# A change to a kernel

A Trainium2 kernel in raw Bass. Each change is traced through the code before it is run; then its result is given, and at the end why.

## The inputs

From the reference program:

~~~python
kernel_name = 'mk_gnn_resnorm_d4_gnn_r32_c984d5'
~~~

The reference program's inputs, by name, type and shape:

~~~text
x: float32 [3125, 32]
src: int32 [100000]
dst: int32 [100000]
edge_type_86: int32 [100000]
L0_gnn_weight: float32 [16, 32, 32]
L0_gnn_w_comp: float32 [86, 16]
L0_gnn_self_loop_weight: float32 [32, 32]
L0_gnn_A1_w: float32 [32, 32]
L0_gnn_A1_b: float32 [32]
L0_gnn_A2_w: float32 [32, 32]
L0_gnn_A2_b: float32 [32]
L0_gnn_rel_emb: float32 [86, 32]
L2_gnn_attn_w: float32 [64]
~~~

## The kernel

This version passes the check below. Parts that the changes do not touch are left out, as marked.

~~~python
from contextlib import ExitStack
from math import sqrt
import concourse.bass as bass
from concourse import mybir
F32, I32 = mybir.dt.float32, mybir.dt.int32
BF16, F16, FP8, U8 = mybir.dt.bfloat16, mybir.dt.float16, mybir.dt.float8e4, mybir.dt.uint8
ALU, ACT, AX = mybir.AluOpType, mybir.ActivationFunctionType, mybir.AxisListType
P = 128
NODES, FEAT = 3125, 32
BLOCKS = -(-NODES // P)
NODES_PAD = BLOCKS * P
EDGES = 100000
TILES = -(-EDGES // P)
RELS, BASES = 86, 16
ROW = 64
BANK = 512
CHUNKS = [(c, min(BANK, NODES - c)) for c in range(0, NODES, BANK)]
PER_BANK = BANK // ROW
STEPS, ALPHA = 10, 0.1
SLOPE, EPS = 0.01, 1e-5
# ... lines 21 to 23 left out
GROUP = 16
GROUPS = -(-NODES // GROUP)
# ... lines 26 to 31 left out
SPAN = PART * GROUP
COLS = GROUPS * GROUP
ADJ_COLS = BLOCKS * P
# ... lines 35 to 40 left out
NOWHERE = NODES_PAD - 1
assert NOWHERE >= (GROUPS + AHEAD) * GROUP
ROWS_BY_SCALAR = 3
PAIRS = BLOCKS * GROUP
assert TURNS * UNROLL == GROUPS and PAIRS <= BANK and WINDOW % RUN == 0
MIXES = BASES + 1
REL_COLS = FEAT + BASES
MIXES_AT_ONCE = 4
MIX_STEPS = -(-MIXES // MIXES_AT_ONCE)
DST_AT = 96
SIDE = DST_AT + GROUP
ADJ_MAX = 16
PARTS = 2 * FEAT + 1
PART_SCALE = 128.0
# ... lines 55 to 60 stand in the diff
ROWS_GATHERED = {P_REL: 3, P_SUM: 1, P_MAX: 2, P_SOFT: 2, P_OUTDEG: 0, P_PROP: 1}
SUM_COLS = {P_REL: FEAT, P_SUM: FEAT + 1, P_SOFT: FEAT + 1, P_OUTDEG: 1, P_PROP: FEAT}
def rows_of(b):
    return min(P, NODES - b * P)
class Chain:
    def __init__(self, eng, sem):
        self.eng, self.sem, self.count, self.loops = eng, sem, 0, []
    def value(self):
        total = self.count
        for var, per_turn, _, _ in self.loops:
            total = var * per_turn + total
        return total
    def link(self, instruction):
        self.step(instruction)
        self.wait()
# ... lines 76 to 82 left out
    def leave(self):
        _, per_turn, turns, start = self.loops.pop()
        assert self.count - start == per_turn, (self.count - start, per_turn)
        self.count = start + turns * per_turn
class Carver:
    def __init__(self, whole, words):
        self.whole, self.words, self.at = whole, words, 0
    def cut(self, cols, dt=F32, n=P, n0=0):
        size = {F32: 4, I32: 4, BF16: 2, F16: 2, FP8: 1}[dt]
        words = -(-cols * size // 4)
        ap = self.whole[n0:n0 + n, self.at:self.at + words]
        self.at += words
        assert self.at <= self.words, (self.at, self.words)
        return (ap if dt == F32 else ap.bitcast(dt))[:, 0:cols]
def gnn(nc, x_pad, edges, weight, w_comp, w_comp_t, self_loop, a1_t, a2_t, rel_emb, attn_w, out):
    ctx = ExitStack()
    with ctx:
        def sb(name, shape, dt=F32):
            return ctx.enter_context(nc.sbuf_tensor(name, shape, dt))
        def sem(name):
            return ctx.enter_context(nc.semaphore(name))
# ... lines 104 to 110 left out
        agg = sb("agg", [P, BLOCKS, FEAT + 1])
        work = sb("work", [P, BLOCKS, FEAT])
        stat = sb("stat", [P, 4, BLOCKS])
        src_norm = sb("src_norm", [P, BLOCKS])
        dst_norm = sb("dst_norm", [P, BLOCKS])
        aggT_parts = sb("aggT", [FEAT + 1, SPAN + COLS])
        aggT = aggT_parts[:, SPAN:SPAN + COLS]
# ... lines 118 to 121 left out
        attn = sb("attn", [P, 2 * FEAT])
        mix = sb("mix", [P, MIXES, FEAT])
        rel_side = sb("rel_side", [DST_AT, REL_COLS])
        ident = sb("ident", [P, P])
        ident_bf = sb("ident_bf", [P, P], BF16)
        ones = sb("ones", [P, P])
        eps = sb("eps", [P, 1])
        pair_no = sb("pair_no", [P, PAIRS], F16)
# ... lines 130 to 134 left out
        flag_parts = sb("flag_parts", [P, 4])
        ADJ_WORDS = -(-BLOCKS * ADJ_COLS // 4)
        adj_words = sb("adj_words", [P, ADJ_WORDS])
        adj = adj_words[:, :].bitcast(FP8)[:, 0:BLOCKS * ADJ_COLS].rearrange("p (b n) -> p b n", b=BLOCKS)
        adj_bytes = adj_words[:, :].bitcast(U8)[:, 0:BLOCKS * ADJ_COLS].rearrange("p (b n) -> p b n", b=BLOCKS)
        old = Carver(adj_words, ADJ_WORDS)
        node_no, hot, top_g = old.cut(NODES), old.cut(NODES), old.cut(NODES)
        rel_row, prod_g = old.cut(REL_ROW), old.cut(FEAT * FEAT).rearrange("p (o i) -> p o i", o=FEAT)
        last_row = old.cut(BLOCKS * ROW).rearrange("p (b c) -> p b c", b=BLOCKS)
        lastT = old.cut(NODES_PAD, n=FEAT)
# ... lines 145 to 147 left out
        zeros = old.cut(BANK)
# ... lines 149 to 151 left out
        ARENA = 21650
        arena = sb("arena", [P, ARENA])
        prep = Carver(arena, ARENA)
        xT = prep.cut(NODES_PAD, n=FEAT + 1)
        checked = prep.cut(PER_ROW * EDGE_COLS, I32, n=ROWS_CHECKED).rearrange("p (e c) -> p e c", c=EDGE_COLS)
        unsorted = prep.cut(PER_ROW, n=ROWS_CHECKED)
        run_last = prep.cut(RUNS, n=ROWS_CHECKED)
        below = prep.cut(WINDOWS * RUNS, n=ROWS_CHECKED).rearrange("p (g r) -> p g r", r=RUNS)
        runs_below = prep.cut(WINDOWS + 1, n=ROWS_CHECKED)
        q_parts = prep.cut(BLOCKS * 3 * FEAT, BF16).rearrange("p (b j f) -> p b j f", b=BLOCKS, j=3)
# ... lines 162 to 167 stand in the diff
        def per_slot(groups=UNROLL, dt=F32):
            return sweep.cut(groups * SLOTS, dt).rearrange("p (u k) -> p u k", u=groups)
        block_of, row_of, inside = per_slot(PART, I32), per_slot(PART, I32), per_slot(PART)
        dst_off, pair_of, row_f, rel_f, score, weight_e = [per_slot() for _ in range(6)]
        coeff = sweep.cut(UNROLL * SLOTS * MIXES).rearrange("p (u k m) -> p u k m", u=UNROLL, k=SLOTS)
# ... lines 173 to 182 left out
        turn_fp8 = sweep.cut(2 * BLOCKS * SPAN, FP8)
        turn_adj = turn_fp8.rearrange("p (h b n) -> p h b n", h=2, b=BLOCKS)
        turn_bytes = turn_fp8.bitcast(U8).rearrange("p (h b n) -> p h b n", h=2, b=BLOCKS)
        square_sums = sweep.cut(GROUPS + 1)
        COUNTS, TURNED, FETCHED, MIXED, MOVED = [bank * BANK for bank in (0, 2, 4, 5, 7)]
        dense = Carver(arena, ARENA)
        parts = dense.cut(2 * BLOCKS * (PARTS + 1), F16).rearrange("p (s b c) -> p s b c", s=2, b=BLOCKS)
        restart = dense.cut(BLOCKS * FEAT).rearrange("p (b f) -> p b f", b=BLOCKS)
# ... lines 191 to 211 stand in the diff
            return ps[0:n, at:at + cols]
        def ps_blocks(cols, b0, b1, n=P):
            return ps[0:n, b0 * ROW:b1 * ROW].rearrange("p (b c) -> p b c", c=ROW)[:, :, 0:cols]
        RUNS_AT = 7 * BANK
        def sum_at(n, k):
            return k * BANK if n == 0 else (SET + (n - 1) % SUM_BANKS) * BANK + k * SUM_AT
# ... lines 218 to 242 left out
        sweep_steps, scalar_turns = sem("sweep_steps"), sem("scalar_turns")
        flags_counted, flags_summed = sem("flags_counted"), sem("flags_summed")
        dense_steps = sem("dense_steps")
        layer_sums, layer_nodes, layer_copied = sem("layer_sums"), sem("layer_nodes"), sem("layer_copied")
        d_root_in, d_root_out = sem("d_root_in"), sem("d_root_out")
# ... lines 248 to 259 stand in the diff
        embedding_in = sem("embedding_in")
        relations_out = sem("relations_out")
        table_ready = [sem(f"table_ready_{p}") for p in range(6)]
        table_stored = sem("table_stored")
# ... lines 264 to 279 left out
        nth_sum = {p: n + 1 for n, p in enumerate(summed)}
# ... lines 281 to 292 left out
        def _(sp):
# ... lines 294 to 367 left out
        def _(pool):
# ... lines 369 to 434 left out
        def _(pe):
            pe.wait_ge(inputs_loaded, 16 * LOADS)
            pe.wait_ge(constants_made, CONSTANTS)
            for b in range(BLOCKS):
                mm = nc.tensor.matmul(ps[0:FEAT, b * P:(b + 1) * P], x[:, b, :], ident[:], start=True, stop=True)
                if b % 4 == 3 or b == BLOCKS - 1:
                    mm.then_inc(xT_out, 1)
            pe.wait_ge(cleared, 2)
            for b in range(BLOCKS):
                if b % 4 == 0:
                    pe.wait_ge(xT_ready, b // 4 + 1)
                mm = nc.tensor.matmul(ps_block(b, 2 * FEAT), xT[:, b * P:(b + 1) * P], a12[:], start=True, stop=True)
                if b % PER_BANK == PER_BANK - 1 or b == BLOCKS - 1:
                    mm.then_inc(projected, 1)
# ... lines 449 to 451 left out
            def run_sweep():
                for s, n in ((pairs_used, 2), (mixed_used, UNROLL), (per_edge_out, UNROLL), (moved_out, 1)):
                    pe.sem_inc(s, n)
                def transpose_side(i, u):
                    pe.wait_ge(side_hot_ready, i * UNROLL + (u + 1))
                    pe.wait_ge(side_hotT_copied, i * UNROLL + (u + 1))
                    for k in range(SLOTS):
                        mm = nc.tensor.matmul(ps[0:SIDE, TURNED + k * P:TURNED + (k + 1) * P],
                                              side_hot[:, u % UNROLL, k, :], ident_bf[:], start=True, stop=True)
                    mm.then_inc(side_hotT_out, 1)
                def fetch_per_edge(i, u):
# ... lines 463 to 467 left out
                    for k in range(SLOTS):
                        for j in range(3):
                            mm = nc.tensor.matmul(ps[:, FETCHED + k * REL_COLS:FETCHED + (k + 1) * REL_COLS],
                                                  side_hotT[:, u % 2, k * P:(k + 1) * P], side[:, s, j, :],
                                                  start=(j == 0), stop=(j == 2))
                    mm.then_inc(per_edge_out, 1)
                def count_pairs(i, u):
# ... lines 475 to 478 left out
                    for k in range(SLOTS):
                        mm = nc.tensor.matmul(ps[:, at:at + PAIRS], row_hot[:, u % 2, k, :], pair_hot[:, u % 2, k, :],
                                              start=(k == 0), stop=(k == SLOTS - 1))
                    mm.then_inc(pairs_used, 1)
                def sum_mixed(i, u):
# ... lines 484 to 486 left out
                    for k in range(SLOTS):
                        q = k % 4
                        mm = nc.tensor.matmul(ps[q * FEAT:(q + 1) * FEAT, at:at + GROUP * MIXES],
                                              xp[:, u % PART, k, 0:FEAT], mixed[:, u % 2, k].rearrange("p d m -> p (d m)"),
                                              start=(k < 4), stop=(k + 4 >= SLOTS), tile_position=(0, q * FEAT))
                    mm.then_inc(mixed_used, 1)
                def times_bases(i, h, mixes):
# ... lines 494 to 496 left out
                    for m in mixes:
                        mm = nc.tensor.matmul(ps[0:FEAT, MOVED:MOVED + SPAN], mix[:, m, :], sumsT[:, at:at + SPAN, m],
                                              start=(m == 0), stop=(m == MIXES - 1))
                    if m == MIXES - 1:
                        mm.then_inc(moved_out, 1)
# ... lines 502 to 517 left out
                nc.tensor.matmul(ps[:, 0:1], ones[:], flag_parts[:, 0:1], start=True, stop=True)\
                  .then_inc(flags_summed, 1)
            def run_dense():
                def to_nodes(cols, nth):
                    for b in range(BLOCKS):
                        if b % 4 == 0:
                            pe.wait_ge(layer_copied, (nth - 1) * len(CHUNKS) + b // 4 + 1)
                        mm = nc.tensor.matmul(ps_block(b, cols, rows_of(b)), aggT[0:cols, b * P:b * P + rows_of(b)],
                                              ident[0:cols, 0:cols], start=True, stop=True)
                    mm.then_inc(layer_nodes, 1)
                def neighbour_sum(before, half, cols):
                    for n in range(SETS):
                        blocks = range(n * SET, min((n + 1) * SET, BLOCKS))
                        if n > SUM_BANKS:
                            pe.wait_ge(set_read, before + (n - SUM_BANKS + 1))
                            pe.sem_inc(tensor_turns, 1)
                        spans = [(0, EARLY), (EARLY, BLOCKS)] if n == 0 else [(0, BLOCKS)]
                        for first, last in spans:
                            for j in blocks:
                                at = sum_at(n, j % SET)
                                for b in range(first, last):
                                    if n == 0 and j == 0 and b % SET == 0:
                                        pe.wait_ge(parts_ready, before + (b // SET + 1))
                                        pe.sem_inc(tensor_turns, 1)
                                    mm = nc.tensor.matmul(ps[:, at:at + cols], adj[:, b, j * P:(j + 1) * P],
                                                          parts[:, half, b, 0:cols],
                                                          start=(b == 0), stop=(b == BLOCKS - 1))
# ... lines 545 to 575 stand in the diff
            def run_general():
                for c in range(FEAT * FEAT // BANK):
                    mm = nc.tensor.matmul(ps[0:RELS, c * BANK:(c + 1) * BANK], wc[:], wb[:, c * BANK:(c + 1) * BANK],
                                          start=True, stop=True)
                mm.then_inc(relations_out, 1)
                pe.sem_inc(tile_done, 1)
                def edge_sums(p, tile):
                    cols = SUM_COLS[p]
                    for c, w in CHUNKS:
                        nc.tensor.matmul(ps[0:cols, c:c + w], zeros[:, 0:cols], zeros[:, 0:w], start=True, stop=False)
                    with pe.Fori(0, TILES) as t:
                        pe.wait_ge(tile_ready, t + tile + 1)
                        for c, w in CHUNKS:
                            mm = nc.tensor.matmul(ps[0:cols, c:c + w], val[:, 0:cols], hot[:, c:c + w],
                                                  start=False, stop=False)
                        mm.then_inc(tile_done, 1)
                    for c, w in CHUNKS:
                        mm = nc.tensor.matmul(ps[0:cols, c:c + w], zeros[:, 0:cols], zeros[:, 0:w], start=False, stop=True)
                    mm.then_inc(sums_out, 1)
                def to_nodes(p, nth):
                    pe.wait_ge(sums_copied, nth)
                    cols = SUM_COLS[p]
                    for b in range(BLOCKS):
                        mm = nc.tensor.matmul(ps_block(b, cols, rows_of(b)), aggT[0:cols, b * P:b * P + rows_of(b)],
                                              ident[0:cols, 0:cols], start=True, stop=True)
                    mm.then_inc(nodes_out, 1)
                def top_to_nodes(nth):
                    pe.wait_ge(top_ready, nth)
                    for b in range(BLOCKS):
                        n = rows_of(b)
                        mm = nc.tensor.matmul(ps[0:n, b * P:(b + 1) * P], top_g[:, b * P:b * P + n], ident[:],
                                              start=True, stop=True)
                    mm.then_inc(top_out, 1)
                for p in range(P_PROP):
# ... lines 610 to 613 left out
                    if p == P_REL:
# ... lines 615 to 617 left out
                        for b in range(BLOCKS):
                            mm = nc.tensor.matmul(ps[0:FEAT, b * P:(b + 1) * P], last_row[:, b, 0:FEAT], ident[:],
                                                  start=True, stop=True)
                        mm.then_inc(lastT_out, 1)
                        pe.wait_ge(lastT_ready, 1)
                        for b in range(BLOCKS):
                            mm = nc.tensor.matmul(ps_block(b, FEAT), lastT[:, b * P:(b + 1) * P], sl[:],
                                                  start=True, stop=True)
                        mm.then_inc(current_out, 1)
# ... lines 627 to 634 left out
        def _(act):
# ... lines 636 to 638 left out
            for nth, c in enumerate(range(0, NODES_PAD, BANK)):
                w = min(BANK, NODES_PAD - c)
                act.wait_ge(xT_out, nth + 1)
                a.copy(xT[0:FEAT, c:c + w], ps[0:FEAT, c:c + w]).then_inc(xT_ready, 1)
            for nth, b in enumerate(range(0, BLOCKS, PER_BANK)):
                e = min(b + PER_BANK, BLOCKS)
                act.wait_ge(projected, nth + 1)
# ... lines 646 to 649 left out
            def run_sweep():
# ... lines 651 to 653 left out
                def make_rows(i, u):
# ... lines 655 to 658 left out
                    for k in range(ROWS_BY_SCALAR):
                        last = a.activation(row_hot[:, h, k, :], row_no[:], ACT.Square, bias=row_f[:, s, k:k + 1],
                                            scale=-1.0)
# ... lines 662 to 664 left out
                    a.activation(hot_rows, hot_rows, ACT.Relu, bias=1.0, scale=-1.0).then_inc(row_hot_ready, 1)
                def copy_side(i, u):
                    act.wait_ge(side_hotT_out, i * UNROLL + (u + 1))
                    act.wait_ge(per_edge_out, i * UNROLL + (u + UNROLL - 1))
                    a.copy(side_hotT[:, u % 2, :], ps[0:SIDE, TURNED:TURNED + WINDOW]).then_inc(side_hotT_copied, 1)
                def copy_per_edge(i, u):
                    act.wait_ge(per_edge_out, i * UNROLL + (u + UNROLL + 1))
                    act.wait_ge(mixed_ready, i * UNROLL + max(u, 1))
                    a.copy(per_edge[:, u % 2].rearrange("p k c -> p (k c)"),
                           ps[:, FETCHED:FETCHED + SLOTS * REL_COLS]).then_inc(per_edge_copied, 1)
                def copy_adj(i, u):
# ... lines 676 to 685 left out
                    a.activation(turn_adj[:, s // PART, :, d0:d0 + GROUP],
                                 ps[:, at:at + PAIRS].rearrange("p (b d) -> p b d", d=GROUP), ACT.Copy,
                                 saturate=False).then_inc(adj_copied, 1)
                def copy_sums(i, u):
# ... lines 690 to 693 left out
                    a.copy(sumsT[:, u * GROUP:(u + 1) * GROUP, :].rearrange("p d m -> p (d m)"),
                           ps[:, at:at + GROUP * MIXES]).then_inc(sumsT_copied, 1)
                def move_adj(i, h):
                    act.wait_ge(adj_copied, i * UNROLL + (h * PART + PART + 2))
                    act.sem_inc(scalar_turns, 1)
                    a.activation(adj_bytes[:, :, bass.ds(i * (2 * SPAN) + h * SPAN, SPAN)], turn_bytes[:, h],
                                 ACT.Copy).then_inc(adj_moved, 1)
                def move_sums(i, h):
                    act.wait_ge(moved_out, i * 2 + (h + 3))
                    act.sem_inc(scalar_turns, 1)
                    a.copy(aggT_parts[0:FEAT, bass.ds(i * (2 * SPAN) + (h + 1) * SPAN, SPAN)],
                           ps[0:FEAT, MOVED:MOVED + SPAN])\
# ... lines 706 to 712 left out
                with act.Fori(0, TURNS) as i:
                    for u in range(UNROLL):
                        act.wait_ge(score_ready, i * UNROLL + (UNROLL + u + 1))
                        a.activation(weight_e[:, u, :], score[:, u, :], ACT.Tanh, scale=1.0 / sqrt(FEAT))\
# ... lines 717 to 726 left out
                move_sums(TURNS, -1)
            def run_dense():
                def root(nth):
                    act.wait_ge(d_root_in, nth)
                    a.activation(stat[:, 2, :], stat[:, 1, :], ACT.Sqrt, bias=eps[:], scale=1.0 / FEAT)\
# ... lines 732 to 759 stand in the diff
                    act.wait_ge(score_out, t + 1)
                    nc.scalar.activation(score_g[:, 1:2], score_g[:, 0:1], ACT.Tanh, scale=1.0 / sqrt(FEAT))\
                       .then_inc(weight_out, 1)
                for n in (1, 2):
                    act.wait_ge(root_in, n)
                    nc.scalar.activation(stat[:, 2, :], stat[:, 1, :], ACT.Sqrt, bias=eps[:], scale=1.0 / FEAT)\
                       .then_inc(root_out, 1)
                with act.Fori(0, TILES) as t:
                    act.wait_ge(score_out, t + (TILES + 1))
                    nc.scalar.activation(score_g[:, 1:2], score_g[:, 0:1], ACT.Exp).then_inc(weight_out, 1)
                act.wait_ge(root_in, 3)
                nc.scalar.activation(stat[:, 2, :], stat[:, 1, :], ACT.Sqrt, bias=eps[:], scale=1.0 / FEAT)\
# ... lines 772 to 776 left out
                nc.scalar.activation(stat[:, 2, :], stat[:, 1, :], ACT.Sqrt, bias=eps[:], scale=1.0 / FEAT)\
# ... lines 778 to 780 left out
        def _(dve):
# ... lines 782 to 784 left out
            def spread(per_node, cols):
                return per_node.unsqueeze(2).to_broadcast([P, BLOCKS, cols])
            def norm_start(link):
                link(v.tensor_reduce(stat[:, 0, :], x[:], AX.X, ALU.add))
                link(v.tensor_scalar(stat[:, 0, :], stat[:, 0, :], -1.0 / FEAT, None, ALU.mult))
                link(v.tensor_tensor(x[:], x[:], spread(stat[:, 0, :], FEAT), ALU.add))
                link(v.tensor_tensor(work[:], x[:], x[:], ALU.mult))
                link(v.tensor_reduce(stat[:, 1, :], work[:], AX.X, ALU.add))
            def norm_end(link):
                link(v.reciprocal(stat[:, 3, :], stat[:, 2, :]))
                link(v.tensor_tensor(x[:], x[:], spread(stat[:, 3, :], FEAT), ALU.mult))
            def split(link, whole, rest, to):
                link(v.tensor_copy(to[0], whole))
                link(v.tensor_tensor(rest, whole, to[0], ALU.subtract))
                link(v.tensor_copy(to[1], rest))
                link(v.tensor_tensor(to[2], rest, to[1], ALU.subtract))
            v.memset(rel_side[:], 0.0).then_inc(cleared, 1)
            for tile, value in ((agg, 0.0), (eps, EPS), (stat, 0.0), (ones, 1.0), (flag_parts, 0.0)):
# ... lines 803 to 807 left out
            link(v.tensor_tensor(unsorted, checked[:, :, 1], checked[:, :, 3], ALU.is_gt))
            link(v.tensor_reduce(runs_below[:, WINDOWS:WINDOWS + 1], unsorted, AX.X, ALU.add))
            link(v.tensor_copy(run_last, checked.rearrange("p (r e) c -> p r (e c)", e=RUN)
                               [:, :, (RUN - 1) * EDGE_COLS + 1]))
            n = [ROWS_CHECKED, WINDOWS, RUNS]
            link(v.tensor_tensor(below, run_last.unsqueeze(1).to_broadcast(n),
# ... lines 814 to 819 stand in the diff
            dve.sem_inc(parts_split, 1)
            dve.wait_ge(side_loaded, 32)
            split(link, rel_side[:], split_rest[0:DST_AT, 0:REL_COLS], [rel_parts[:, j, :] for j in range(3)])
            dve.wait_ge(runs_summed, 1)
            link(v.tensor_copy(found[:, 0:WINDOWS + 1], ps[0:1, RUNS_AT:RUNS_AT + WINDOWS + 1]))
            link(v.tensor_scalar(window_at[0:1, 0:WINDOWS], found[:, 0:WINDOWS], float(RUN), None, ALU.mult))
            link(v.tensor_tensor(flag_parts[0:1, 1:2], found[:, 1:2], found[:, 0:1], ALU.subtract))
            span = unsorted[0:1, 0:GROUPS]
            link(v.tensor_tensor(span, found[:, 1:GROUPS + 1], found[:, 0:GROUPS], ALU.subtract))
# ... lines 829 to 834 stand in the diff
            dve.wait_ge(parts_stored, 32)
            dve.wait_ge(rows_stored, 16)
            dve.sem_inc(flag_ready, 1)
            def run_sweep():
# ... lines 839 to 841 left out
                link(v.tensor_copy(side[0:DST_AT], rel_parts.unsqueeze(1).to_broadcast([DST_AT, UNROLL, 3, REL_COLS])))
# ... lines 843 to 848 left out
                def decode(i, h):
# ... lines 850 to 858 left out
                    step(v.tensor_tensor(off, dst, first_dst[:, bass.ds(i * UNROLL + h * PART, PART)].unsqueeze(2)
                                         .to_broadcast([P, PART, SLOTS]), ALU.subtract))
                    chain.wait()
                    step(v.tensor_copy(row_f[:, own, :], row_of))
                    step(v.tensor_scalar(hot, off, 0.0, None, ALU.is_ge))
# ... lines 864 to 866 left out
                    step(v.scalar_tensor_tensor(out=pair, in0=block_of, scalar=float(GROUP), in1=off,
                                                op0=ALU.mult, op1=ALU.add))
# ... lines 869 to 892 left out
                def score_edges(i, u):
# ... lines 894 to 896 left out
                    v.tensor_reduce(score[:, u, :], product, AX.X, ALU.add).then_inc(score_ready, 1)
                def make_mixed(i, u):
# ... lines 899 to 905 left out
                    v.tensor_tensor(mixed[:, u % 2], side_hot[:, u, :, DST_AT:SIDE].unsqueeze(3).to_broadcast(n),
                                    coeff[:, u].unsqueeze(2).to_broadcast(n), ALU.mult).then_inc(mixed_ready, 1)
# ... lines 908 to 929 left out
                link(v.tensor_reduce(flag_parts[:, 1:2], square_sums, AX.X, ALU.max))
                link(v.tensor_scalar(flag_parts[:, 0:1], flag_parts[:, 1:2], float(ADJ_MAX ** 2), None, ALU.is_gt))
                dve.sem_inc(flags_counted, 1)
                dve.wait_ge(flags_summed, 1)
                link(v.tensor_scalar(flag_parts[0:1, 3:4], ps[0:1, 0:1], 1.0, None, ALU.min))
                link(v.tensor_copy(flags[0:1, 1:2], flag_parts[0:1, 3:4]))
            def run_dense():
                chain = Chain(dve, dense_steps)
                link = chain.link
                def layer_norm(nth):
                    norm_start(link)
                    dve.sem_inc(d_root_in, 1)
                    dve.wait_ge(d_root_out, nth)
                    norm_end(link)
                def to_agg(cols, nth):
                    dve.wait_ge(layer_nodes, nth)
                    for b in range(0, BLOCKS - 1, PER_BANK):
                        link(v.tensor_copy(agg[:, b:b + PER_BANK, 0:cols], ps_blocks(cols, b, b + PER_BANK)))
                    n = rows_of(BLOCKS - 1)
                    link(v.tensor_copy(agg[0:n, BLOCKS - 1:BLOCKS, 0:cols], ps_blocks(cols, BLOCKS - 1, BLOCKS, n)))
                def chunk_blocks(c):
                    b0 = CHUNKS[c][0] // P
                    return b0, min(b0 + 4, BLOCKS), P if c + 1 < len(CHUNKS) else rows_of(BLOCKS - 1)
                def set_blocks(n):
                    return n * SET, min((n + 1) * SET, BLOCKS)
                def summed(n, cols):
                    b0, b1 = set_blocks(n)
                    to_next = BANK if n == 0 else SUM_AT
                    blocks = ps[:, sum_at(n, 0):sum_at(n, 0) + SET * to_next].rearrange("p (k c) -> p k c", c=to_next)
                    return blocks[:, 0:b1 - b0, cols]
                def both_parts(n):
                    return summed(n, slice(0, 2 * FEAT)).rearrange("p k (h f) -> p k f h", h=2)
                HIGH, LOW, COUNT = slice(0, FEAT), slice(FEAT, 2 * FEAT), slice(2 * FEAT, PARTS)
                dve.sem_inc(layer_copied, len(CHUNKS))
                link(v.memset(parts[:, 1, :, COUNT], 1.0))
                to_agg(FEAT, 1)
                link(v.tensor_scalar(work[:], agg[:, :, 0:FEAT], 0.0, None, ALU.max))
                link(v.tensor_tensor(x[:], x[:], work[:], ALU.add))
                layer_norm(1)
                for n in range(SETS):
                    b0, b1 = set_blocks(n)
                    link(v.tensor_scalar(parts[:, 1, b0:b1, HIGH], x[:, b0:b1, :], PART_SCALE, None, ALU.mult))
                    link(v.scalar_tensor_tensor(out=parts[:, 1, b0:b1, LOW], in0=x[:, b0:b1, :], scalar=PART_SCALE,
                                                in1=parts[:, 1, b0:b1, HIGH], op0=ALU.mult, op1=ALU.subtract))
                    dve.sem_inc(parts_ready, 1)
                for n in range(SETS):
                    b0, b1 = set_blocks(n)
                    dve.wait_ge(set_summed, n + 1)
                    link(v.tensor_reduce(work[:, b0:b1, :], both_parts(n), AX.X, ALU.add))
                    link(v.tensor_scalar(dst_norm[:, b0:b1].unsqueeze(2), summed(n, COUNT), 1.0, None, ALU.max))
                    dve.sem_inc(set_read, 1)
                    link(v.scalar_tensor_tensor(out=x[:, b0:b1, :], in0=work[:, b0:b1, :], scalar=1.0 / PART_SCALE,
                                                in1=x[:, b0:b1, :], op0=ALU.mult, op1=ALU.add))
                layer_norm(2)
                def own_scores(half, to):
# ... lines 985 to 1058 stand in the diff
                    b0, b1 = set_blocks(n)
                    link(v.tensor_copy(parts[:, half, b0:b1, HIGH], work[:, b0:b1, :]))
                    link(v.tensor_tensor(parts[:, half, b0:b1, LOW], work[:, b0:b1, :], parts[:, half, b0:b1, HIGH],
                                         ALU.subtract))
# ... lines 1063 to 1065 left out
                def propagate(before, half):
                    for n in range(SETS):
                        b0, b1 = set_blocks(n)
                        new = work[:, b0:b1, :]
                        dve.wait_ge(set_summed, before + (n + 1))
                        link(v.tensor_reduce(new, both_parts(n), AX.X, ALU.add))
                        dve.sem_inc(set_read, 1)
                        link(v.tensor_tensor(new, new, keep[:, b0:b1].unsqueeze(2).to_broadcast([P, b1 - b0, FEAT]),
                                             ALU.mult))
                        link(v.tensor_tensor(new, new, restart[:, b0:b1, :], ALU.add))
# ... lines 1076 to 1081 left out
                link(v.tensor_tensor(work[:], work[:], spread(unscale, FEAT), ALU.mult))
                link(v.tensor_tensor(x[:], x[:], work[:], ALU.add))
                layer_norm(5)
                dve.sem_inc(result_ready, 1)
            def run_general():
                chain = Chain(dve, general_steps)
                link = chain.link
                def layer_norm(_, roots):
                    norm_start(link)
                    dve.sem_inc(root_in, 1)
                    dve.wait_ge(root_out, roots)
                    norm_end(link)
                def sums_to_nodes(p, nth):
                    cols = SUM_COLS[p]
                    dve.wait_ge(sums_out, nth)
# ... lines 1097 to 1099 left out
                    dve.wait_ge(nodes_out, nth)
# ... lines 1101 to 1106 left out
                def top_to_nodes(nth):
                    dve.sem_inc(top_ready, 1)
                    dve.wait_ge(top_out, nth)
# ... lines 1110 to 1304 left out
~~~

## The check

Each version is built for the chip and then run in the instruction-level simulator with its race detector on. The run must end, and the outputs must be finite and agree with the reference within bounds. A version can fail by a data race, a semaphore race, a deadlock, NaN or inf, wrong values, a read of memory that it has not written, or a refusal by the build. The simulator fills memory that was never written with NaN and refuses most reads of bytes that still belong to an earlier tile.

## Change 1, to the kernel above

~~~diff
--- before.py
+++ after.py
@@ -55,6 +55,11 @@
 SET = 4
 SETS = -(-BLOCKS // SET)
 SUM_AT = 72
+SOFT = FEAT + 1
+SOFT_SCALE = 8192.0
+SOFT_PER_BANK = 7
+MASKS = 4
+SRC_NORM_MAX, DST_NORM_MAX = 0.945, 100.0
 SUM_BANKS = 8 - SET
 EARLY = 5 * SET
 P_REL, P_SUM, P_MAX, P_SOFT, P_OUTDEG, P_PROP = range(6)
@@ -162,6 +167,7 @@
         rel_parts = prep.cut(3 * REL_COLS, BF16, n=DST_AT).rearrange("p (j c) -> p j c", j=3)
         split_rest = prep.cut(BLOCKS * FEAT)
         found = prep.cut(WINDOWS + 1, n=1)
+        norm_parts = prep.cut(2 * FEAT + 4, n=1)
         sweep = Carver(arena, ARENA)
         side = sweep.cut(UNROLL * 3 * REL_COLS, BF16, n=SIDE).rearrange("p (u j c) -> p u j c", u=UNROLL, j=3)
         window = sweep.cut(UNROLL * SLOTS * EDGE_COLS, I32).rearrange("p (u k c) -> p u k c", u=UNROLL, k=SLOTS)
@@ -191,21 +197,19 @@
         keep, unscale = dense.cut(BLOCKS), dense.cut(BLOCKS)
         counted = dense.cut(NODES, BF16)
         src_count = dense.cut(BLOCKS)
-        s_src, s_src_small, s_dst, s_max, level = [dense.cut(BLOCKS) for _ in range(5)]
+        s_src, s_dst, least, level, top = [dense.cut(BLOCKS) for _ in range(5)]
+        by_src = dense.cut(2 * BLOCKS).rearrange("p (e b) -> p e b", e=2)
+        by_dst = dense.cut(2 * BLOCKS).rearrange("p (e b) -> p e b", e=2)
         spread_of = dense.cut(4)
-        keep_at = dense.at
-        row1, row2 = dense.cut(NODES), dense.cut(NODES)
-        shared_at = dense.at
-        diag1, diag2 = dense.cut(NODES_PAD), dense.cut(NODES_PAD)
-        dense.at = keep_at
-        top = dense.cut(NODES)
-        dense.at = shared_at
-        PIECES = [(0, 2 * BANK), (2 * BANK, 2 * BANK), (4 * BANK, NODES - 4 * BANK)]
-        EXP_BUFFERS = 4
-        exps = dense.cut(EXP_BUFFERS * 2 * PIECES[-1][1]).rearrange("p (s e c) -> p s e c", s=EXP_BUFFERS, e=2)
-        def exp_pieces():
-            for n in range(BLOCKS * len(PIECES)):
-                yield (n, n % EXP_BUFFERS, n // len(PIECES)) + PIECES[n % len(PIECES)]
+        score_row = dense.cut(NODES_PAD)
+        zero_row = dense.cut(SOFT_PER_BANK * 2 * SOFT, F16)
+        scaled = dense.cut(2 * BLOCKS * SOFT).rearrange("p (e b c) -> p e b c", e=2, b=BLOCKS)
+        soft_parts = dense.cut(BLOCKS * 4 * SOFT, F16).rearrange("p (b h e c) -> p b h e c", b=BLOCKS, h=2, e=2)
+        minus_small = dense.cut(BLOCKS * 2 * SOFT, F16).rearrange("p (b h c) -> p b h c", b=BLOCKS, h=2)
+        above = dense.cut(MASKS * NODES_PAD, FP8).rearrange("p (m n) -> p m n", m=MASKS)
+        soft_sums = dense.cut(2 * BLOCKS * SOFT).rearrange("p (e b c) -> p e b c", e=2, b=BLOCKS)
+        def soft_at(j):
+            return (4 + j // SOFT_PER_BANK) * BANK + j % SOFT_PER_BANK * 2 * SOFT
         ps = ctx.enter_context(nc.psum_tensor("ps", [P, 8 * BANK], F32))
         def ps_block(b, cols, n=P, first_bank=0):
             at = first_bank * BANK + b * ROW
@@ -248,12 +252,11 @@
         parts_ready, set_summed, set_read = sem("parts_ready"), sem("set_summed"), sem("set_read")
         degree_out = sem("degree_out")
         range_in, range_out = sem("range_in"), sem("range_out")
-        d_top_ready, d_top_out = sem("d_top_ready"), sem("d_top_out")
-        level_ready, diag1_ready, diag2_ready = sem("level_ready"), sem("diag1_ready"), sem("diag2_ready")
-        row1_out, row2_out = sem("row1_out"), sem("row2_out")
-        row1_copied, row2_copied = sem("row1_copied"), sem("row2_copied")
-        larger_ready = sem("larger_ready")
-        exps_ready, soft_ready, soft_used = sem("exps_ready"), sem("soft_ready"), sem("soft_used")
+        s_dst_ready, score_row_out, score_row_copied = sem("s_dst_ready"), sem("score_row_out"), sem("score_row_copied")
+        arguments_ready, factors_ready = sem("arguments_ready"), sem("factors_ready")
+        scaled_ready, high_ready = sem("scaled_ready"), sem("high_ready")
+        soft_parts_ready = sem("soft_parts_ready")
+        above_ready, above_used, soft_summed = sem("above_ready"), sem("above_used"), sem("soft_summed")
         general_steps = sem("general_steps")
         turns, vector_turns = sem("turns"), sem("vector_turns")
         general_made = sem("general_made")
@@ -545,31 +548,34 @@
                         mm.then_inc(set_summed, 1)
                 to_nodes(FEAT, 1)
                 neighbour_sum(0, 1, PARTS)
-                pe.wait_ge(d_top_ready, 1)
+                pe.wait_ge(s_dst_ready, 1)
                 for b in range(BLOCKS):
-                    n = rows_of(b)
-                    mm = nc.tensor.matmul(ps[0:n, b * P:(b + 1) * P], top[:, b * P:b * P + n], ident[:],
+                    mm = nc.tensor.matmul(ps[:, b * P:(b + 1) * P], s_dst[:, b:b + 1].to_broadcast([P, P]), ident[:],
                                           start=True, stop=True)
                     if b % 4 == 3 or b == BLOCKS - 1:
-                        mm.then_inc(d_top_out, 1)
-                for at, w in CHUNKS:
-                    pe.wait_ge(diag1_ready, -(-(at + w) // P))
-                    nc.tensor.matmul(ps[:, at:at + w], ones[:], diag1[:, at:at + w], start=True, stop=True)\
-                      .then_inc(row1_out, 1)
-                for c, (at, w) in enumerate(CHUNKS):
-                    pe.wait_ge(row1_copied, c + 1)
-                    pe.wait_ge(diag2_ready, -(-(at + w) // P))
-                    nc.tensor.matmul(ps[:, at:at + w], ones[:], diag2[:, at:at + w], start=True, stop=True)\
-                      .then_inc(row2_out, 1)
-                pe.wait_ge(row2_copied, len(CHUNKS))
-                for nth, buf, b, at, w in exp_pieces():
-                    pe.wait_ge(soft_ready, nth + 1)
-                    for c in range(0, w, BANK):
-                        cw = min(BANK, w - c)
-                        mm = nc.tensor.matmul(ps[0:FEAT + 1, at + c:at + c + cw], agg[:, b, :],
-                                              exps[:, buf, 1, c:c + cw], start=(b == 0), stop=(b == BLOCKS - 1))
-                    mm.then_inc(soft_used, 1)
-                to_nodes(FEAT + 1, 2)
+                        mm.then_inc(score_row_out, 1)
+                pe.wait_ge(score_row_copied, len(CHUNKS))
+                for at in range(0, BLOCKS, SOFT_PER_BANK):
+                    nc.tensor.matmul(ps[:, soft_at(at):soft_at(at) + SOFT_PER_BANK * 2 * SOFT], zero_row[0:1, 0:P],
+                                     zero_row[0:1, :], start=True, stop=False)
+                pe.wait_ge(soft_parts_ready, 2)
+                for b in range(BLOCKS):
+                    for j in range(BLOCKS):
+                        for h in range(2):
+                            nc.tensor.matmul(ps[0:rows_of(j), soft_at(j) + SOFT:soft_at(j) + 2 * SOFT],
+                                             adj[:, b, j * P:j * P + rows_of(j)], minus_small[:, b, h, :],
+                                             start=False, stop=False)
+                    pe.wait_ge(above_ready, b + 1)
+                    for j in range(BLOCKS):
+                        for h in range(2):
+                            mm = nc.tensor.matmul(ps[0:rows_of(j), soft_at(j):soft_at(j) + 2 * SOFT],
+                                                  above[:, b % MASKS, j * P:j * P + rows_of(j)],
+                                                  soft_parts[:, b, h].rearrange("p e c -> p (e c)"), start=False, stop=False)
+                    mm.then_inc(above_used, 1)
+                for at in range(0, BLOCKS, SOFT_PER_BANK):
+                    mm = nc.tensor.matmul(ps[:, soft_at(at):soft_at(at) + SOFT_PER_BANK * 2 * SOFT], zero_row[0:1, 0:P],
+                                          zero_row[0:1, :], start=False, stop=True)
+                mm.then_inc(soft_summed, 1)
                 with pe.Fori(0, STEPS // 2) as s:
                     neighbour_sum(s * (2 * SETS) + SETS, 0, 2 * FEAT)
                     neighbour_sum(s * (2 * SETS) + 2 * SETS, 1, 2 * FEAT)
@@ -732,28 +738,26 @@
                      .then_inc(d_root_out, 1)
                 root(1)
                 root(2)
+                for c, (at, w) in enumerate(CHUNKS):
+                    act.wait_ge(score_row_out, c + 1)
+                    a.copy(score_row[:, at:at + w], ps[:, at:at + w]).then_inc(score_row_copied, 1)
+                act.wait_ge(arguments_ready, 1)
+                a.activation(by_src[:, 0, :], level, ACT.Exp)
+                a.activation(by_src[:, 1, :], level, ACT.Exp, scale=SLOPE)
+                a.activation(by_dst.rearrange("p e b -> p (e b)"), by_dst.rearrange("p e b -> p (e b)"), ACT.Exp)\
+                 .then_inc(factors_ready, 1)
+                act.wait_ge(scaled_ready, 1)
+                a.copy(soft_parts[:, :, 0].rearrange("p b e c -> p e b c"), scaled).then_inc(high_ready, 1)
+                act.wait_ge(soft_parts_ready, 1)
+                a.activation(minus_small, soft_parts[:, :, :, 1, :], ACT.Copy, scale=-1.0).then_inc(soft_parts_ready, 1)
                 for b in range(BLOCKS):
                     a.activation(counted, adj[:, b, 0:NODES], ACT.Copy, accum_out=src_count[:, b:b + 1])\
                      .then_inc(degree_out, 1)
                     act.wait_ge(degree_out, b + 1)
-                act.wait_ge(level_ready, 1)
-                for b in range(BLOCKS):
-                    a.activation(diag1[:, b * P:(b + 1) * P], ident[:], ACT.Copy, scale=level[:, b:b + 1])\
-                     .then_inc(diag1_ready, 1)
-                for c, (at, w) in enumerate(CHUNKS):
-                    act.wait_ge(row1_out, c + 1)
-                    a.copy(row1[:, at:at + w], ps[:, at:at + w]).then_inc(row1_copied, 1)
-                act.wait_ge(row2_copied, len(CHUNKS))
-                for nth, buf, b, at, w in exp_pieces():
-                    if nth >= EXP_BUFFERS:
-                        act.wait_ge(soft_used, nth - EXP_BUFFERS + 1)
-                    a.activation(exps[:, buf, 0, 0:w], row1[:, at:at + w], ACT.Exp, bias=s_src[:, b:b + 1])
-                    a.activation(exps[:, buf, 1, 0:w], row2[:, at:at + w], ACT.Exp, bias=s_src_small[:, b:b + 1])\
-                     .then_inc(exps_ready, 1)
-                root(3)
-                act.wait_ge(d_root_in, 4)
+                act.wait_ge(d_root_in, 3)
                 a.activation(src_norm[:], src_norm[:], ACT.Sqrt)
                 a.activation(dst_norm[:], dst_norm[:], ACT.Sqrt).then_inc(d_root_out, 1)
+                root(4)
                 root(5)
             def run_general():
                 with act.Fori(0, TILES) as t:
@@ -814,6 +818,12 @@
                                  first_dst[0:ROWS_CHECKED, :].unsqueeze(2).to_broadcast(n), ALU.is_lt))
             link(v.tensor_reduce(runs_below[:, 0:WINDOWS], below, AX.X, ALU.add))
             dve.sem_inc(runs_counted, 1)
+            squared, norms, wide = norm_parts[:, 0:2 * FEAT], norm_parts[:, 2 * FEAT:2 * FEAT + 2], norm_parts[:, 2 * FEAT + 2:]
+            link(v.tensor_tensor(squared, attn[0:1, :], attn[0:1, :], ALU.mult))
+            link(v.tensor_reduce(norms, squared.rearrange("p (e f) -> p e f", e=2), AX.X, ALU.add))
+            link(v.tensor_scalar(wide[:, 0:1], norms[:, 0:1], SRC_NORM_MAX, None, ALU.is_gt))
+            link(v.tensor_scalar(wide[:, 1:2], norms[:, 1:2], DST_NORM_MAX, None, ALU.is_gt))
+            link(v.tensor_tensor(wide[:, 0:1], wide[:, 0:1], wide[:, 1:2], ALU.max))
             dve.wait_ge(dst_rows_made, 1)
             rest = split_rest.rearrange("p (b f) -> p b f", b=BLOCKS)
             split(link, dst_rows[:], rest, [q_parts[:, :, j, :] for j in range(3)])
@@ -829,6 +839,7 @@
             link(v.tensor_reduce(flag_parts[0:1, 1:2], span, AX.X, ALU.max))
             link(v.tensor_scalar(flag_parts[0:1, 1:2], flag_parts[0:1, 1:2], WINDOW / RUN - 1.0, None, ALU.is_gt))
             link(v.tensor_tensor(flag_parts[0:1, 2:3], flag_parts[0:1, 1:2], found[:, WINDOWS:WINDOWS + 1], ALU.max))
+            link(v.tensor_tensor(flag_parts[0:1, 2:3], flag_parts[0:1, 2:3], wide[:, 0:1], ALU.max))
             link(v.tensor_scalar(flag_parts[0:1, 2:3], flag_parts[0:1, 2:3], 1.0, None, ALU.min))
             link(v.tensor_copy(flags[0:1, 0:1], flag_parts[0:1, 2:3]))
             link(v.tensor_copy(flags[0:1, 1:2], flag_parts[0:1, 2:3]))
@@ -985,74 +996,64 @@
                     w = attn[:, half * FEAT:(half + 1) * FEAT].unsqueeze(1).to_broadcast([P, BLOCKS, FEAT])
                     link(v.tensor_tensor(work[:], x[:], w, ALU.mult))
                     link(v.tensor_reduce(to, work[:], AX.X, ALU.add))
+                own_scores(1, s_dst)
+                dve.sem_inc(s_dst_ready, 1)
                 own_scores(0, s_src)
-                link(v.tensor_reduce(spread_of[:, 0:1], s_src, AX.X, ALU.max, apply_absolute_value=True))
+                link(v.tensor_reduce(spread_of[:, 0:1], s_src, AX.X, ALU.max))
                 dve.sem_inc(range_in, 1)
+                link(v.tensor_scalar(least, s_src, -1.0, None, ALU.mult))
                 dve.wait_ge(range_out, 1)
-                link(v.tensor_scalar(spread_of[:, 2:3], spread_of[:, 1:2], 1e-30, 4.0, ALU.max, ALU.mult))
-                link(v.reciprocal(spread_of[:, 3:4], spread_of[:, 2:3]))
-                link(v.tensor_scalar(s_max, s_src, spread_of[:, 3:4], 0.75, ALU.mult, ALU.add))
-                link(v.tensor_scalar(top, adj[:, 0, 0:NODES], s_max[:, 0:1], None, ALU.min))
-                for b in range(1, BLOCKS):
-                    link(v.scalar_tensor_tensor(out=top, in0=adj[:, b, 0:NODES], scalar=s_max[:, b:b + 1], in1=top,
-                                                op0=ALU.min, op1=ALU.max))
-                dve.sem_inc(d_top_ready, 1)
-                own_scores(1, s_dst)
-                link(v.tensor_scalar(s_src_small, s_src, SLOPE, None, ALU.mult))
-                link(v.tensor_copy(agg[:, :, 0:FEAT], x[:]))
-                link(v.memset(agg[:, :, FEAT:FEAT + 1], 1.0))
-                for c in range(len(CHUNKS)):
-                    b0, b1, n = chunk_blocks(c)
-                    dve.wait_ge(d_top_out, c + 1)
-                    link(v.tensor_reduce(s_max[0:n, b0:b1], ps[0:n, b0 * P:b1 * P].rearrange("p (b c) -> p b c", c=P),
-                                         AX.X, ALU.max))
-                link(v.tensor_scalar(s_max, s_max, -0.75, spread_of[:, 2:3], ALU.add, ALU.mult))
-                link(v.tensor_tensor(s_max, s_max, s_dst, ALU.add))
-                link(v.scalar_tensor_tensor(out=s_max, in0=s_max, scalar=SLOPE, in1=s_max, op0=ALU.mult, op1=ALU.max))
-                link(v.tensor_tensor(level, s_dst, s_max, ALU.subtract))
-                dve.sem_inc(level_ready, 1)
-                link(v.scalar_tensor_tensor(out=s_dst, in0=s_dst, scalar=SLOPE, in1=s_max, op0=ALU.mult,
-                                            op1=ALU.subtract))
+                link(v.tensor_scalar(level, s_src, spread_of[:, 1:2], None, ALU.subtract))
+                link(v.tensor_scalar(by_dst[:, 0, :], s_dst, spread_of[:, 1:2], None, ALU.add))
+                link(v.scalar_tensor_tensor(out=top, in0=by_dst[:, 0, :], scalar=SLOPE, in1=by_dst[:, 0, :],
+                                            op0=ALU.mult, op1=ALU.max))
+                link(v.scalar_tensor_tensor(out=by_dst[:, 1, :], in0=by_dst[:, 0, :], scalar=SLOPE, in1=top,
+                                            op0=ALU.mult, op1=ALU.subtract))
+                link(v.tensor_tensor(by_dst[:, 0, :], by_dst[:, 0, :], top, ALU.subtract))
+                dve.sem_inc(arguments_ready, 1)
+                link(v.memset(zero_row, 0.0))
+                dve.wait_ge(factors_ready, 1)
+                both = [P, 2, BLOCKS, FEAT]
+                link(v.scalar_tensor_tensor(out=scaled[:, :, :, 0:FEAT], in0=x[:].unsqueeze(1).to_broadcast(both),
+                                            scalar=SOFT_SCALE, in1=by_src.unsqueeze(3).to_broadcast(both),
+                                            op0=ALU.mult, op1=ALU.mult))
+                link(v.tensor_scalar(scaled[:, :, :, FEAT], by_src, SOFT_SCALE, None, ALU.mult))
+                dve.sem_inc(scaled_ready, 1)
+                link(v.tensor_scalar(by_dst[:, 1, :], by_dst[:, 1, :], -1.0, None, ALU.mult))
+                dve.wait_ge(high_ready, 1)
+                link(v.tensor_tensor(soft_parts[:, :, 1].rearrange("p b e c -> p e b c"), scaled,
+                                     soft_parts[:, :, 0].rearrange("p b e c -> p e b c"), ALU.subtract))
+                dve.sem_inc(soft_parts_ready, 1)
+                dve.wait_ge(score_row_copied, len(CHUNKS))
                 for b in range(BLOCKS):
-                    v.tensor_scalar(diag2[:, b * P:(b + 1) * P], ident[:], s_dst[:, b:b + 1], None, ALU.mult)\
-                     .then_inc(diag2_ready, 1)
-                for c, (at, w) in enumerate(CHUNKS):
-                    dve.wait_ge(row2_out, c + 1)
-                    v.tensor_copy(row2[:, at:at + w], ps[:, at:at + w]).then_inc(row2_copied, 1)
-                def mask(nth, buf, b, at, w):
-                    dve.wait_ge(larger_ready, nth + 1)
-                    v.scalar_tensor_tensor(out=exps[:, buf, 1, 0:w], in0=exps[:, buf, 0, 0:w], scalar=1.0,
-                                           in1=adj[:, b, at:at + w], op0=ALU.min, op1=ALU.mult)\
-                     .then_inc(soft_ready, 1)
-                before = None
-                for piece in exp_pieces():
-                    nth, buf, b, at, w = piece
-                    dve.wait_ge(exps_ready, nth + 1)
-                    v.tensor_tensor(exps[:, buf, 0, 0:w], exps[:, buf, 0, 0:w], exps[:, buf, 1, 0:w], ALU.max)\
-                     .then_inc(larger_ready, 1)
-                    if before:
-                        mask(*before)
-                    before = piece
-                mask(*before)
-                dve.wait_ge(soft_used, len(PIECES) * BLOCKS)
-                for at, w in CHUNKS:
-                    v.tensor_copy(aggT[:, at:at + w], ps[0:FEAT + 1, at:at + w]).then_inc(layer_copied, 1)
-                to_agg(FEAT + 1, 2)
-                link(v.tensor_scalar(stat[:, 0, :], agg[:, :, FEAT], 1e-30, None, ALU.max))
-                link(v.reciprocal(stat[:, 1, :], stat[:, 0, :]))
-                link(v.tensor_tensor(work[:], agg[:, :, 0:FEAT], spread(stat[:, 1, :], FEAT), ALU.mult))
-                link(v.tensor_tensor(x[:], x[:], work[:], ALU.add))
-                layer_norm(3)
+                    if b >= MASKS:
+                        dve.wait_ge(above_used, b - MASKS + 1)
+                    v.scalar_tensor_tensor(out=above[:, b % MASKS, 0:NODES], in0=score_row[:, 0:NODES],
+                                           scalar=least[:, b:b + 1], in1=adj[:, b, 0:NODES],
+                                           op0=ALU.is_ge, op1=ALU.mult, saturate=False).then_inc(above_ready, 1)
                 dve.wait_ge(degree_out, BLOCKS)
                 link(v.tensor_scalar(src_norm[:], src_count, 1.0, None, ALU.max))
                 dve.sem_inc(d_root_in, 1)
-                dve.wait_ge(d_root_out, 4)
+                dve.wait_ge(d_root_out, 3)
                 link(v.tensor_scalar(unscale, src_norm[:], 1.0 / PART_SCALE, None, ALU.mult))
                 link(v.reciprocal(stat[:, 0, :], src_norm[:]))
                 link(v.tensor_scalar(src_norm[:], stat[:, 0, :], PART_SCALE, None, ALU.mult))
                 link(v.reciprocal(keep, dst_norm[:]))
                 link(v.scalar_tensor_tensor(out=keep, in0=keep, scalar=1.0 - ALPHA, in1=stat[:, 0, :],
                                             op0=ALU.mult, op1=ALU.mult))
+                dve.wait_ge(soft_summed, 1)
+                for b0 in range(0, BLOCKS, SOFT_PER_BANK):
+                    b1 = min(b0 + SOFT_PER_BANK, BLOCKS)
+                    sums = ps[:, soft_at(b0):soft_at(b0) + (b1 - b0) * 2 * SOFT]
+                    link(v.tensor_tensor(soft_sums[:, :, b0:b1, :], sums.rearrange("p (b e c) -> p e b c", e=2, c=SOFT),
+                                         by_dst[:, :, b0:b1].unsqueeze(3).to_broadcast([P, 2, b1 - b0, SOFT]), ALU.mult))
+                total = soft_sums[:, 0]
+                link(v.tensor_tensor(total, total, soft_sums[:, 1], ALU.add))
+                link(v.tensor_scalar(stat[:, 0, :], total[:, :, FEAT], 1e-30, None, ALU.max))
+                link(v.reciprocal(stat[:, 1, :], stat[:, 0, :]))
+                link(v.tensor_tensor(work[:], total[:, :, 0:FEAT], spread(stat[:, 1, :], FEAT), ALU.mult))
+                link(v.tensor_tensor(x[:], x[:], work[:], ALU.add))
+                layer_norm(4)
                 link(v.tensor_tensor(work[:], x[:], spread(src_norm[:], FEAT), ALU.mult))
                 link(v.tensor_scalar(restart, work[:], ALPHA, None, ALU.mult))
                 def split_set(n, half):
~~~

### Trace

1. Hunks in order.
- Constants: SOFT=33, SOFT_PER_BANK=7, MASKS=4, norm limits.
- Prep carve: norm_parts, 68 words on one partition.
- Dense carve: the row, diag and exps buffers go. by_src, by_dst, score_row, zero_row, scaled, soft_parts, minus_small, above and soft_sums come, with `soft_at` over banks 4 to 7.
- Semaphores: the old softmax set is replaced by s_dst_ready, score_row_out, score_row_copied, arguments_ready, factors_ready, scaled_ready, high_ready, soft_parts_ready, above_ready, above_used and soft_summed.
- PE: score rows into banks 0 to 6, zero matmuls into banks 4 to 7, masked sums, closing zero matmuls.
- ACT: score row copies, three Exps, splits, degree counts, renumbered roots.
- DVE prep: attention norms feed a flag.
- DVE dense: the new softmax.

2. Space. Dense words: parts 1650, restart 800, keep and unscale 50, counted 1563, src_count 25, five block rows 125, by_src and by_dst 100, spread_of 4. That reaches 4317. score_row 3200 gives 7517, and zero_row takes 7*66 F16 = 462 elements = 231 words, up to 7748. scaled 1650, soft_parts 1650, minus_small 825, above 3200 and soft_sums 1650 give 16723. This is well below 21650, and Carver's assertion holds. The prep total has unseen members, but it grows by only 68 words.

3. PSUM geometry. `soft_at(0)`=2048, `soft_at(7)`=2560 and `soft_at(21)`=3584. Each zero matmul covers 462 columns of a 512-column bank, so none crosses a bank. Block 24 sits at 3584+3*66=3782 and ends at 3848, below 4046. The opening matmul has `start=True` once per bank over all 128 partitions, then everything accumulates with `start=False`. That matches the first_mm rule in the Trainium skill's PSUM page, since all groups in the bank share one opening. The last block writes 53 partitions, and its remaining rows hold the zeros of the opener. So the DVE read of 128 rows meets written bytes.

4. PE score rows. `pe.wait_ge(s_dst_ready, 1)` follows layer_norm(2) and own_scores(1) on DVE, and by then every set has been read. The 25 matmuls write 3200 columns. score_row_out reaches 1 at b=3, 6 at b=23 and 7 at b=24. ACT waits c+1 for c=0..6 and copies 512 columns six times and then 53. The bank being copied is finished and PE moves to the next bank. No bank is shared.

5. PE then runs `pe.wait_ge(score_row_copied, len(CHUNKS))`. This count reaches 7 from ACT's copies alone. Banks 4 to 6 are therefore free to overwrite. Bank 7 was last used by neighbour_sum and was read before s_dst_ready.

6. Next come the operands of the opener: `zero_row[0:1, 0:P]` and `zero_row[0:1, :]`. Who writes zero_row? The printed writer is `link(v.memset(zero_row, 0.0))` on DVE, after `dve.sem_inc(arguments_ready, 1)`. Does a wait of PE cover it? PE's last waits before the opener are s_dst_ready and score_row_copied. DVE increments s_dst_ready before own_scores(0), before the reduction, and before `dve.wait_ge(range_out, 1)`. So it comes well before the memset.

7. Could score_row_copied carry the order indirectly? On ACT the seven copies stand before `act.wait_ge(arguments_ready, 1)` and wait only on score_row_out, which PE raises itself. Nothing in that loop depends on DVE past s_dst_ready. Even arguments_ready is raised ahead of the memset. The first PE wait that covers the memset is `pe.wait_ge(soft_parts_ready, 2)`, because DVE raises its part after `link(v.memset...)`. That wait stands after the opening loop has already read zero_row four times.

8. The reverse order is unguarded too: DVE's memset waits for range_out and not for PE. So the write of arena words 7517 to 7748 and the PE read of partition 0 of them are unordered in both directions. The Trainium skill's overview says engines run independently and meet only through semaphores. By time, PE has 25 fp32 matmuls plus ACT's copies to get through, while DVE has two wide passes, a cross-partition exchange through range_in and range_out, and seven small ops. Either may come first. If PE is first, it multiplies leftover arena bytes, which may be NaN as F16. If DVE is first, the values are right but the pair is still unordered.

9. Remaining places: factors. ACT writes by_src twice and by_dst in place, with the increment on the last. The Trainium skill calls ACT's queue strict FIFO, and DVE waits factors_ready before reading. The negation of by_dst[1] follows that wait.

10. soft_parts_ready has two incrementers. DVE raises it to 1, ACT waits for 1, then its activation raises it to 2. The value 2 can come only from both in that order, so it is no semaphore race.

11. Masks. For b=0..3 no wait; b=4 waits above_used 1 and reuses slot 0; b=24 waits 21. PE waits above_ready b+1, and its above matmuls end in above_used. The minus_small matmuls need only soft_parts_ready 2. The circle is open, so there is no deadlock. score_row is read in 0:3125, exactly what was copied. PE's last block stops at column 3072+53=3125 of above.

12. Sign check. Columns SOFT to 2*SOFT collect above*e1 - adj*e1, the negated sum of the lower branch, and by_dst[1] is negated, so the product is positive. The test s_dst >= -s_src selects the unscaled branch. The total then divides out the factor 8192 with the count column. The values are right if zero_row is zero.

13. Roots. d_root_in takes 1, 2, then 3 from the degree step, then 4 and 5 from layer_norm. ACT has root(1), root(2), a wait for 3, root(4), root(5). DVE waits d_root_out 3 and then 4 and 5. The counts agree. The next neighbour_sum waits parts_ready, raised after soft_sums has read banks 4 to 7.

14. Weighing. The fault of steps 6 to 8 holds on every schedule as an unordered pair: DVE's memset of zero_row against PE's opening matmuls. NaN or a stale read is only possible, depending on timing. The rest closes on the printed lines. Expected outcome: the race detector reports zero_row in the dense path, a data race.

Verdict before the run: it fails with a data race (chance of passing: 6 in 100).

### Result

The version failed with a data race.

~~~text
RaceCondition: Single-core race (core 0)
READ(arena) without proper synchronization with prior op WRITE(arena) which is DVE instruction #2822, but this READ is only synchronized with DVE instructions through #2812.
Prior Instruction I-8714 : DVE Memset out=[dt.uint32@arena_set+7517:[[21650, 128], [1, 231]]] mode=Const constant=0  update:S[dense_steps]++1
Current Instruction I-2918 :  PE Matmult wait:S[score_row_copied]>=7 out=[dt.float32@ps_set+2048:[[4096, 128], [1, 462]]] in=[dt.float16@arena_set+15034:[[43300, 1], [1, 462]], dt.float16@arena_set+15034:[[43300, 1], [1, 128]]] start_tensor_calc=True stop_tensor_calc=False tile_size=(32, 128) tile_position=(0, 0) 
~~~

## Trying a fix

Steps 6 to 8 hold. The message pairs DVE's memset of `zero_row` (words 7517 to 7747 of `arena`, F16 offset 15034) with PE's opening matmul at `ps` column 2048. That matmul waits only for `score_row_copied` at 7, which carries DVE's order through #2812, short of #2822.

~~~diff
--- before.py
+++ after.py
@@ -998,4 +998,5 @@
                     link(v.tensor_reduce(to, work[:], AX.X, ALU.add))
                 own_scores(1, s_dst)
+                link(v.memset(zero_row, 0.0))
                 dve.sem_inc(s_dst_ready, 1)
                 own_scores(0, s_src)
@@ -1012,5 +1013,4 @@
                 link(v.tensor_tensor(by_dst[:, 0, :], by_dst[:, 0, :], top, ALU.subtract))
                 dve.sem_inc(arguments_ready, 1)
-                link(v.memset(zero_row, 0.0))
                 dve.wait_ge(factors_ready, 1)
                 both = [P, 2, BLOCKS, FEAT]
~~~

The memset is linked, so DVE has waited for its completion before raising `s_dst_ready`, and PE waits for that before the score matmuls and the opener. No count or space changes, because one link only moves. The earlier write falls after `layer_norm(2)`, when the sweep's readers of those words are likely done. The main risk is a second fault that the race hid in the new softmax, such as accuracy or a left-out line. Chance of passing: 87 in 100.

The patched version passed the check.

The run confirms that the moved memset closes the race and that no second fault shows in this check; the patched version was not run on a chip. The patch cures the fault: `link` has waited for the memset before DVE raises `s_dst_ready`. PE's score matmuls now also wait for this memset. The pass bears out, for this check, that the sweep's readers of those words are ordered before the earlier memset.

## Why change 1 failed

The deciding rule, from the overview page of the Trainium skill, is that engines run independently and only semaphores order them. A semaphore value carries only what stands before its increment.

Before the change these lines were safe because the softmax sums needed no constant opener. Each group opened with `start=(b == 0)` on `agg` and `exps`, behind `pe.wait_ge(soft_ready, nth + 1)`, which DVE raised after writing both.

A chip could be harmed: if PE reads first, the opener multiplies leftover bytes and seeds the sums with them. If DVE finishes first, the values hold. Neither is run on a chip.

The trace in hindsight. The verdict before the run was right. Steps 6 and 7 decided it: the writer stands after `arguments_ready`, and no PE wait before the opener covers it.

Step 8 names words 7517 to 7748; the last word of `zero_row` is 7747, and 7748 is the first word of `scaled`. The conclusion does not depend on it.

The pass of the patched version bears out the masks, signs and root counts of steps 11 to 13 for the simulator. The message lists the memset as the prior op in this run, but the order on a chip stays open, since no semaphore orders the two.

To carry over. When a new constant buffer feeds an early matmul, find its memset and check that some wait of the consumer before its first read is on a semaphore value that can be reached only once that memset has completed, directly or through another engine, not merely that some later wait is.
